# A change to a kernel

A Trainium2 kernel in Tile. Each change is traced through the code before it is run; then its result is given, and at the end why.

## The kernel

This version passes the check below.

~~~python
import math
from contextlib import ExitStack
import concourse.bass as bass
import concourse.tile as tile
from concourse import mybir
from concourse.masks import make_identity
from concourse._compat import with_exitstack
F32 = mybir.dt.float32
AF = mybir.ActivationFunctionType
ALU = mybir.AluOpType
P = 128
EPS = 1e-5
ALPHA = 0.2
NEG = -1000000000.0
MASKED = -1e30
MIN_INIT = 3e38
@with_exitstack
def kernel_body(
    ctx: ExitStack,
    tc: tile.TileContext,
    x: bass.AP,
    xt: bass.AP,
    adj: bass.AP,
    w: bass.AP,
    wt: bass.AP,
    a: bass.AP,
    wqt: bass.AP,
    wkt: bass.AP,
    wvt: bass.AP,
    wot: bass.AP,
    bq: bass.AP,
    bk: bass.AP,
    bv: bass.AP,
    bo: bass.AP,
    out: bass.AP,
):
    nc = tc.nc
    B, N, F = x.shape
    F1 = w.shape[1]
    H = 8
    D = F // H
    NB = N // P
    FC = F // P
    OC = F1 // P
    NP = H // 2
    SCALE = 1.0 / math.sqrt(D)
    assert math.frexp(SCALE)[0] == 0.5 and D == 64
    const = ctx.enter_context(tc.tile_pool(name="const", bufs=1))
    io = ctx.enter_context(tc.tile_pool(name="io", bufs=1))
    act = ctx.enter_context(tc.tile_pool(name="act", bufs=1))
    prob = ctx.enter_context(tc.tile_pool(name="prob", bufs=2))
    small = ctx.enter_context(tc.tile_pool(name="small", bufs=4))
    ps_s = ctx.enter_context(tc.tile_pool(name="ps_s", bufs=3, space=bass.MemoryType.PSUM))
    ps_t = ctx.enter_context(tc.tile_pool(name="ps_t", bufs=2, space=bass.MemoryType.PSUM))
    ps_m = ctx.enter_context(tc.tile_pool(name="ps_m", bufs=3, space=bass.MemoryType.PSUM))
    ident = const.tile([P, P], F32, name="ident")
    make_identity(nc, ident)
    eps = const.tile([P, 1], F32, name="eps")
    nc.gpsimd.memset(eps, EPS)
    w_sb = const.tile([P, FC, F1 + 1], F32, name="w_sb")
    wn_sb = const.tile([P, FC, P], F32, name="wn_sb")
    mask0 = const.tile([P, NB, N], F32, name="mask0")
    mask1 = const.tile([P, NB, N], F32, name="mask1")
    wq_sb = const.tile([P, FC, F], F32, name="wq_sb")
    wk_sb = const.tile([P, FC, F], F32, name="wk_sb")
    wv_sb = const.tile([P, FC, F], F32, name="wv_sb")
    wo_sb = const.tile([P, FC, F], F32, name="wo_sb")
    bq_sb = const.tile([P, FC], F32, name="bq_sb")
    bk_sb = const.tile([P, FC], F32, name="bk_sb")
    bv_sb = const.tile([P, F], F32, name="bv_sb")
    bo_sb = const.tile([P, F], F32, name="bo_sb")
    def load_x(b):
        xt_sb = io.tile([P, FC, N], F32, name=f"xt_{b}", tag="xt")
        nc.sync.dma_start(xt_sb, xt[b].rearrange("(c p) n -> p c n", p=P))
        x_sb = io.tile([P, NB, F], F32, name=f"x_{b}", tag="x")
        nc.sync.dma_start(x_sb, x[b].rearrange("(c p) f -> p c f", p=P))
        return xt_sb, x_sb
    nc.sync.dma_start(w_sb[:, :, :F1], w.rearrange("(c p) o -> p c o", p=P))
    loaded = {0: load_x(0)}
    wt_sb = prob.tile([P, OC, F], F32, name="wt_sb", tag="e", bufs=1)
    nc.scalar.dma_start(wt_sb, wt.rearrange("(c p) f -> p c f", p=P))
    a_sb = const.tile([P, OC, 2], F32, name="a_sb")
    nc.scalar.dma_start(a_sb, a)
    adj_sb = act.tile([P, NB, N], adj.dtype, name="adj_sb", tag="x1t")
    nc.scalar.dma_start(adj_sb, adj.rearrange("(c p) n -> p c n", p=P))
    for c in range(NB):
        nc.vector.tensor_scalar(
            mask0[:, c, :], adj_sb[:, c, :], -1.0, -NEG, ALU.add, ALU.mult
        )
        nc.vector.tensor_scalar(
            mask1[:, c, :], adj_sb[:, c, :], 0.0, MASKED, ALU.is_equal, ALU.mult
        )
    for dst, src in ((wq_sb, wqt), (wk_sb, wkt), (wv_sb, wvt), (wo_sb, wot)):
        nc.scalar.dma_start(dst, src.rearrange("(c p) d -> p c d", p=P))
    nc.gpsimd.dma_start(bq_sb, bq)
    nc.gpsimd.dma_start(bk_sb, bk)
    nc.gpsimd.dma_start(bv_sb, bv.partition_broadcast(P))
    nc.gpsimd.dma_start(bo_sb, bo.partition_broadcast(P))
    pa = ps_m.tile([P, FC, 2], F32, name="pa", tag="m")
    for c in range(FC):
        for o in range(OC):
            nc.tensor.matmul(
                pa[:, c, :],
                wt_sb[:, o, c * P : (c + 1) * P],
                a_sb[:, o, :],
                start=(o == 0),
                stop=(o == OC - 1),
            )
    nc.vector.tensor_copy(w_sb[:, :, F1 : F1 + 1], pa[:, :, 0:1])
    for c in range(FC):
        nc.vector.tensor_copy(wn_sb[:, c, :], pa[:, c, 1:2].to_broadcast([P, P]))
    def matmul_f(ps, lhs, rhs):
        for c in range(FC):
            nc.tensor.matmul(ps, lhs(c), rhs(c), start=(c == 0), stop=(c == FC - 1))
    def layernorm(z, name):
        stats = small.tile([P, NB, 6], F32, name=f"stats_{name}", tag="stats")
        mv = small.tile([P, NB, 2], F32, name=f"mv_{name}", tag="mv")
        for i in range(NB):
            nc.vector.bn_stats(stats[:, i, :], z[:, i, :])
            nc.vector.bn_aggr(mv[:, i, :], stats[:, i, :])
        rstd = small.tile([P, NB], F32, name=f"rstd_{name}", tag="rstd")
        nc.scalar.activation(rstd, mv[:, :, 1], AF.Sqrt, bias=eps)
        nc.vector.reciprocal(rstd, rstd)
        for i in range(NB):
            nc.vector.tensor_scalar(
                z[:, i, :],
                z[:, i, :],
                mv[:, i, 0:1],
                rstd[:, i : i + 1],
                ALU.subtract,
                ALU.mult,
            )
    def exp_rows(p, scores, mask, total, name):
        least = small.tile([P, 1], F32, name=f"least_{name}", tag="least")
        nc.vector.tensor_tensor_reduce(
            out=p,
            in0=scores,
            in1=mask,
            scale=-1.0,
            scalar=MIN_INIT,
            op0=ALU.add,
            op1=ALU.min,
            accum_out=least,
        )
        nc.scalar.activation(p, p, AF.Exp, bias=least, scale=-1.0, accum_out=total)
    def transpose_rows(dst, src, c, name, engine):
        pt = ps_t.tile([P, NB * P], F32, name=f"pt_{name}", tag="t")
        for i in range(NB):
            nc.tensor.transpose(
                pt[:, i * P : (i + 1) * P], src[:, i, c * P : (c + 1) * P], ident
            )
        if engine == "act":
            nc.scalar.copy(dst, pt)
        else:
            nc.vector.tensor_copy(dst, pt)
    st = {}
    def layer0_scores(b):
        xt_sb, x_sb = loaded[b]
        h_sb = act.tile([P, NB, F1 + 1], F32, name=f"h_{b}", tag="h")
        z = act.tile([P, NB, F], F32, name=f"x1_{b}", tag="x1")
        for i in range(NB):
            ph = ps_m.tile([P, F1 + 1], F32, name=f"ph_{b}_{i}", tag="m")
            matmul_f(
                ph, lambda c: xt_sb[:, c, i * P : (i + 1) * P], lambda c: w_sb[:, c, :]
            )
            nc.scalar.copy(h_sb[:, i, :], ph)
            nc.gpsimd.tensor_tensor(
                z[:, i, F1:], x_sb[:, i, F1:], h_sb[:, i, :F1], ALU.add
            )
        pn = ps_m.tile([P, N], F32, name=f"pn_{b}", tag="m")
        matmul_f(pn, lambda c: wn_sb[:, c, :], lambda c: xt_sb[:, c, :])
        e = prob.tile([P, NB, N], F32, name=f"e_{b}", tag="e", bufs=1)
        total = small.tile([P, NB], F32, name=f"tot0_{b}", tag="total", bufs=6)
        for i in range(NB):
            ei = e[:, i, :]
            nc.scalar.activation(ei, pn, AF.Identity, bias=h_sb[:, i, F1 : F1 + 1])
            nc.vector.scalar_tensor_tensor(ei, ei, ALPHA, ei, ALU.mult, ALU.max)
        for i in range(NB):
            exp_rows(e[:, i, :], e[:, i, :], mask0[:, i, :], total[:, i : i + 1], f"0_{b}_{i}")
        nc.vector.reciprocal(total, total)
        st["l0", b] = h_sb, z, e, total
    def layer0_values(b):
        x_sb = loaded.pop(b)[1]
        h_sb, z, e, total = st.pop(("l0", b))
        et = prob.tile([P, NB, N], F32, name=f"et_{b}", tag="pt")
        for j in range(NB):
            transpose_rows(et[:, j, :], e, j, f"e_{b}_{j}", "act" if j % 2 else "dve")
        for i in range(NB):
            po = ps_m.tile([P, F1], F32, name=f"po_{b}_{i}", tag="m")
            for j in range(NB):
                nc.tensor.matmul(
                    po,
                    et[:, j, i * P : (i + 1) * P],
                    h_sb[:, j, :F1],
                    start=(j == 0),
                    stop=(j == NB - 1),
                )
            nc.vector.scalar_tensor_tensor(
                z[:, i, :F1], po, total[:, i : i + 1], x_sb[:, i, :F1], ALU.mult, ALU.add
            )
        layernorm(z, f"0_{b}")
        if b + 1 < B:
            loaded[b + 1] = load_x(b + 1)
        res = act.tile([P, NB, F], F32, name=f"res_{b}", tag="res", bufs=2)
        for i in range(NB):
            nc.gpsimd.tensor_tensor(res[:, i, :], z[:, i, :], bo_sb, ALU.add)
        st["x1", b] = z
        st["res", b] = res
    def transpose_x1(b):
        z = st.pop(("x1", b))
        x1t = act.tile([P, FC, N], F32, name=f"x1t_{b}", tag="x1t")
        for c in range(FC):
            transpose_rows(x1t[:, c, :], z, c, f"x1_{b}_{c}", "act" if c % 2 else "dve")
        st["x1t", b] = x1t
    def project_qk(b, hp):
        x1t = st["x1t", b]
        cols = slice(hp * P, (hp + 1) * P)
        for what, w_t, bias in (("q", wq_sb, bq_sb), ("k", wk_sb, bk_sb)):
            ps = ps_m.tile([P, N], F32, name=f"p{what}_{b}_{hp}", tag="m")
            matmul_f(ps, lambda c: w_t[:, c, cols], lambda c: x1t[:, c, :])
            t = act.tile([P, N], F32, name=f"{what}_{b}_{hp}", tag=what, bufs=3)
            if what == "q":
                nc.vector.tensor_scalar(
                    t, ps, bias[:, hp : hp + 1], SCALE, ALU.add, ALU.mult
                )
            else:
                nc.scalar.activation(t, ps, AF.Identity, bias=bias[:, hp : hp + 1])
            st[what, b, hp] = t
    def project_v(b):
        x1t = st["x1t", b]
        v = act.tile([P, NB, F], F32, name=f"v_{b}", tag="v", bufs=2)
        for i in range(NB):
            ps = ps_m.tile([P, F], F32, name=f"pv_{b}_{i}", tag="m")
            matmul_f(
                ps, lambda c: x1t[:, c, i * P : (i + 1) * P], lambda c: wv_sb[:, c, :]
            )
            nc.vector.tensor_tensor(v[:, i, :], ps, bv_sb, ALU.add)
        st["v", b] = v
    def head_scores(b, hp):
        q, k = st.pop(("q", b, hp)), st.pop(("k", b, hp))
        heads = []
        for j in range(2):
            p = prob.tile([P, NB, N], F32, name=f"p_{b}_{hp}_{j}", tag="p", bufs=4)
            total = small.tile([P, NB], F32, name=f"tot_{b}_{hp}_{j}", tag="total", bufs=6)
            heads.append((p, total))
        for i in range(NB):
            for j, (p, total) in enumerate(heads):
                rows = slice(j * D, (j + 1) * D)
                ps = ps_s.tile([P, N], F32, name=f"ps_{b}_{hp}_{i}_{j}", tag="s")
                nc.tensor.matmul(
                    ps, q[rows, i * P : (i + 1) * P], k[rows, :], start=True, stop=True
                )
                exp_rows(
                    p[:, i, :], ps, mask1[:, i, :], total[:, i : i + 1], f"{b}_{hp}_{i}_{j}"
                )
        for p, total in heads:
            nc.vector.reciprocal(total, total)
            for i in range(NB):
                nc.vector.tensor_scalar(
                    p[:, i, :], p[:, i, :], total[:, i : i + 1], None, ALU.mult
                )
        st["p", b, hp] = [p for p, _ in heads]
    def head_values(b, hp):
        v = st["v", b]
        if hp == 0:
            st["ot", b] = act.tile([P, NP, N], F32, name=f"ot_{b}", tag="ot")
        pts = []
        for j, p in enumerate(st.pop(("p", b, hp))):
            pt = prob.tile([P, NB, N], F32, name=f"pt_{b}_{hp}_{j}", tag="pt")
            for c in range(NB):
                transpose_rows(
                    pt[:, c, :], p, c, f"p_{b}_{hp}_{j}_{c}", "act" if c % 2 else "dve"
                )
            pts.append(pt)
        po = ps_m.tile([P, N], F32, name=f"pav_{b}_{hp}", tag="m")
        for j, pt in enumerate(pts):
            head = 2 * hp + j
            for c in range(NB):
                nc.tensor.matmul(
                    po[j * D : (j + 1) * D, :],
                    v[:, c, head * D : (head + 1) * D],
                    pt[:, c, :],
                    start=(c == 0),
                    stop=(c == NB - 1),
                )
        nc.scalar.copy(st["ot", b][:, hp, :], po)
    def finish(b):
        ot, res = st.pop(("ot", b)), st.pop(("res", b))
        for i in range(NB):
            ps = ps_m.tile([P, F], F32, name=f"pf_{b}_{i}", tag="m")
            matmul_f(
                ps, lambda c: ot[:, c, i * P : (i + 1) * P], lambda c: wo_sb[:, c, :]
            )
            nc.vector.tensor_tensor(res[:, i, :], ps, res[:, i, :], ALU.add)
        layernorm(res, f"1_{b}")
        nc.sync.dma_start(out[b].rearrange("(c p) f -> p c f", p=P), res)
    layer0_scores(0)
    layer0_values(0)
    transpose_x1(0)
    project_v(0)
    project_qk(0, 0)
    before = None
    for b in range(B):
        more = b + 1 < B
        for hp in range(NP):
            head_scores(b, hp)
            if hp + 1 < NP:
                project_qk(b, hp + 1)
            if before is not None:
                head_values(*before)
            before = (b, hp)
            if hp == 0 and b > 0:
                finish(b - 1)
            if more:
                if hp == 0:
                    layer0_scores(b + 1)
                elif hp == 1:
                    layer0_values(b + 1)
                elif hp == 2:
                    transpose_x1(b + 1)
                else:
                    project_v(b + 1)
                    project_qk(b + 1, 0)
    head_values(*before)
    finish(B - 1)
def kernel(
    x,
    adj,
    L0_gnn_W,
    L0_gnn_a,
    L1_gnn_Wq,
    L1_gnn_bq,
    L1_gnn_Wk,
    L1_gnn_bk,
    L1_gnn_Wv,
    L1_gnn_bv,
    L1_gnn_Wo,
    L1_gnn_bo,
):
    import numpy as np
    import concourse.bacc as bacc
    from concourse.bass_utils import run_bass_kernel_spmd
    x, adj, W, a, Wq, bq, Wk, bk, Wv, bv, Wo, bo = (
        np.asarray(v)
        for v in (
            x, adj, L0_gnn_W, L0_gnn_a, L1_gnn_Wq, L1_gnn_bq, L1_gnn_Wk, L1_gnn_bk,
            L1_gnn_Wv, L1_gnn_bv, L1_gnn_Wo, L1_gnn_bo,
        )
    )
    laid_out = {
        "x": x,
        "xt": x.transpose(0, 2, 1),
        "adj": adj,
        "w": W,
        "wt": W.T,
        "a": a.reshape(2, -1, P).transpose(2, 1, 0),
        "wqt": Wq.T,
        "wkt": Wk.T,
        "wvt": Wv.T,
        "wot": Wo.T,
        "bq": bq.reshape(-1, P).T,
        "bk": bk.reshape(-1, P).T,
        "bv": bv,
        "bo": bo,
    }
    nc = bacc.Bacc("TRN2", target_bir_lowering=False, num_devices=1)
    arrays, args = {}, []
    for name, v in laid_out.items():
        v = np.ascontiguousarray(v)
        arrays[f"in_{name}_dram"] = v
        args.append(
            nc.dram_tensor(
                f"in_{name}_dram", v.shape, mybir.dt.from_np(v.dtype), kind="ExternalInput"
            ).ap()
        )
    args.append(nc.dram_tensor("out_0_dram", x.shape, F32, kind="ExternalOutput").ap())
    with tile.TileContext(nc) as tc:
        kernel_body(tc, *args)
    r = run_bass_kernel_spmd(nc, [arrays], core_ids=[0])
    return r.results[0]["out_0_dram"]
~~~

## The check

Each version is built for the chip and then run in the instruction-level simulator with its race detector on. The run must end, and the outputs must be finite and agree with the reference within bounds. A version can fail by a data race, a semaphore race, a deadlock, NaN or inf, wrong values, a read of memory that it has not written, or a refusal by the build. The simulator fills memory that was never written with NaN and refuses most reads of bytes that still belong to an earlier tile. Tile gives a tile its slot at its first write; tiles of one tag take their slots in the order in which the code first writes them, while other ready work may be reordered; a deadlock over slots is found when the kernel is built.

## Change 1, to the kernel above

~~~diff
--- before.py
+++ after.py
@@ -6,9 +6,11 @@
 from concourse.masks import make_identity
 from concourse._compat import with_exitstack
 F32 = mybir.dt.float32
+BF16 = mybir.dt.bfloat16
 AF = mybir.ActivationFunctionType
 ALU = mybir.AluOpType
 P = 128
+G = 32
 EPS = 1e-5
 ALPHA = 0.2
 NEG = -1000000000.0
@@ -50,52 +52,74 @@
     act = ctx.enter_context(tc.tile_pool(name="act", bufs=1))
     prob = ctx.enter_context(tc.tile_pool(name="prob", bufs=2))
     small = ctx.enter_context(tc.tile_pool(name="small", bufs=4))
-    ps_s = ctx.enter_context(tc.tile_pool(name="ps_s", bufs=3, space=bass.MemoryType.PSUM))
-    ps_t = ctx.enter_context(tc.tile_pool(name="ps_t", bufs=2, space=bass.MemoryType.PSUM))
-    ps_m = ctx.enter_context(tc.tile_pool(name="ps_m", bufs=3, space=bass.MemoryType.PSUM))
+    dram = ctx.enter_context(tc.tile_pool(name="dram", bufs=2, space=bass.MemoryType.DRAM))
+    ps_s = ctx.enter_context(tc.tile_pool(name="ps_s", bufs=4, space=bass.MemoryType.PSUM))
+    ps_m = ctx.enter_context(tc.tile_pool(name="ps_m", bufs=4, space=bass.MemoryType.PSUM))
+    ctx.enter_context(tc.manual_schedule(engines={mybir.EngineType.PE}))
     ident = const.tile([P, P], F32, name="ident")
     make_identity(nc, ident)
     eps = const.tile([P, 1], F32, name="eps")
     nc.gpsimd.memset(eps, EPS)
-    w_sb = const.tile([P, FC, F1 + 1], F32, name="w_sb")
-    wn_sb = const.tile([P, FC, P], F32, name="wn_sb")
-    mask0 = const.tile([P, NB, N], F32, name="mask0")
-    mask1 = const.tile([P, NB, N], F32, name="mask1")
+    w_sb = const.tile([P, FC, 2 + F1], F32, name="w_sb")
+    mask0 = const.tile([P, NB, N], BF16, name="mask0")
+    mask0t = const.tile([P, NB, N], BF16, name="mask0t")
+    mask1 = const.tile([P, NB, N], BF16, name="mask1")
     wq_sb = const.tile([P, FC, F], F32, name="wq_sb")
     wk_sb = const.tile([P, FC, F], F32, name="wk_sb")
     wv_sb = const.tile([P, FC, F], F32, name="wv_sb")
     wo_sb = const.tile([P, FC, F], F32, name="wo_sb")
     bq_sb = const.tile([P, FC], F32, name="bq_sb")
+    bqs_sb = const.tile([P, FC], F32, name="bqs_sb")
     bk_sb = const.tile([P, FC], F32, name="bk_sb")
-    bv_sb = const.tile([P, F], F32, name="bv_sb")
+    bv_sb = const.tile([P, FC], F32, name="bv_sb")
     bo_sb = const.tile([P, F], F32, name="bo_sb")
-    def load_x(b):
+    st = {}
+    def load_xt(b):
         xt_sb = io.tile([P, FC, N], F32, name=f"xt_{b}", tag="xt")
         nc.sync.dma_start(xt_sb, xt[b].rearrange("(c p) n -> p c n", p=P))
-        x_sb = io.tile([P, NB, F], F32, name=f"x_{b}", tag="x")
+        st["xt", b] = xt_sb
+    def load_x(b):
+        x_sb = io.tile([P, NB, F], F32, name=f"x_{b}", tag="x", bufs=3)
         nc.sync.dma_start(x_sb, x[b].rearrange("(c p) f -> p c f", p=P))
-        return xt_sb, x_sb
-    nc.sync.dma_start(w_sb[:, :, :F1], w.rearrange("(c p) o -> p c o", p=P))
-    loaded = {0: load_x(0)}
-    wt_sb = prob.tile([P, OC, F], F32, name="wt_sb", tag="e", bufs=1)
+        st["x1", b] = x_sb
+    nc.sync.dma_start(w_sb[:, :, 2:], w.rearrange("(c p) o -> p c o", p=P))
+    load_xt(0)
+    load_x(0)
+    wt_sb = prob.tile([P, OC, F], F32, name="wt_sb", tag="pt", bufs=1)
     nc.scalar.dma_start(wt_sb, wt.rearrange("(c p) f -> p c f", p=P))
     a_sb = const.tile([P, OC, 2], F32, name="a_sb")
     nc.scalar.dma_start(a_sb, a)
-    adj_sb = act.tile([P, NB, N], adj.dtype, name="adj_sb", tag="x1t")
+    adj_sb = prob.tile([P, NB, N], adj.dtype, name="adj_sb", tag="t", bufs=2)
     nc.scalar.dma_start(adj_sb, adj.rearrange("(c p) n -> p c n", p=P))
+    adjp_sb = prob.tile([P, NB, N], adj.dtype, name="adjp_sb", tag="t", bufs=2)
+    for g in range(4):
+        nc.scalar.dma_start(
+            adjp_sb[g * G : (g + 1) * G],
+            adj[g * P : (g + 1) * P].rearrange("(i q) n -> q i n", q=G),
+        )
+    maskf = prob.tile([P, NB, N], F32, name="maskf", tag="et", bufs=1)
     for c in range(NB):
         nc.vector.tensor_scalar(
-            mask0[:, c, :], adj_sb[:, c, :], -1.0, -NEG, ALU.add, ALU.mult
-        )
+            maskf[:, c, :], adj_sb[:, c, :], -1.0, -NEG, ALU.add, ALU.mult
+        )
+        nc.vector.tensor_copy(mask0[:, c, :], maskf[:, c, :])
+    for c in range(NB):
         nc.vector.tensor_scalar(
-            mask1[:, c, :], adj_sb[:, c, :], 0.0, MASKED, ALU.is_equal, ALU.mult
-        )
-    for dst, src in ((wq_sb, wqt), (wk_sb, wkt), (wv_sb, wvt), (wo_sb, wot)):
+            mask1[:, c, :].rearrange("p (g i q) -> p i g q", g=4, i=NB),
+            adjp_sb[:, c, :].rearrange("p (i g q) -> p i g q", g=4, i=NB),
+            0.0,
+            MASKED,
+            ALU.is_equal,
+            ALU.mult,
+        )
+    for dst, src in ((wv_sb, wvt), (wq_sb, wqt), (wk_sb, wkt), (wo_sb, wot)):
         nc.scalar.dma_start(dst, src.rearrange("(c p) d -> p c d", p=P))
     nc.gpsimd.dma_start(bq_sb, bq)
     nc.gpsimd.dma_start(bk_sb, bk)
-    nc.gpsimd.dma_start(bv_sb, bv.partition_broadcast(P))
+    with nc.allow_non_contiguous_dma(reason="512 numbers, once"):
+        nc.gpsimd.dma_start(bv_sb, bv.rearrange("(c p) -> p c", p=P))
     nc.gpsimd.dma_start(bo_sb, bo.partition_broadcast(P))
+    nc.vector.tensor_scalar(bqs_sb, bq_sb, SCALE, None, ALU.mult)
     pa = ps_m.tile([P, FC, 2], F32, name="pa", tag="m")
     for c in range(FC):
         for o in range(OC):
@@ -106,12 +130,19 @@
                 start=(o == 0),
                 stop=(o == OC - 1),
             )
-    nc.vector.tensor_copy(w_sb[:, :, F1 : F1 + 1], pa[:, :, 0:1])
-    for c in range(FC):
-        nc.vector.tensor_copy(wn_sb[:, c, :], pa[:, c, 1:2].to_broadcast([P, P]))
+    nc.vector.tensor_copy(w_sb[:, :, :2], pa)
+    for j in range(NB):
+        pm = ps_m.tile([P, N], F32, name=f"pm_{j}", tag="m")
+        for i in range(NB):
+            nc.tensor.transpose(
+                pm[:, i * P : (i + 1) * P], maskf[:, i, j * P : (j + 1) * P], ident
+            )
+        nc.scalar.copy(mask0t[:, j, :], pm)
     def matmul_f(ps, lhs, rhs):
         for c in range(FC):
             nc.tensor.matmul(ps, lhs(c), rhs(c), start=(c == 0), stop=(c == FC - 1))
+    def psum(name):
+        return ps_m.tile([P, N], F32, name=name, tag="m")
     def layernorm(z, name):
         stats = small.tile([P, NB, 6], F32, name=f"stats_{name}", tag="stats")
         mv = small.tile([P, NB, 2], F32, name=f"mv_{name}", tag="mv")
@@ -130,10 +161,9 @@
                 ALU.subtract,
                 ALU.mult,
             )
-    def exp_rows(p, scores, mask, total, name):
-        least = small.tile([P, 1], F32, name=f"least_{name}", tag="least")
+    def minus_max(out, scores, mask, least):
         nc.vector.tensor_tensor_reduce(
-            out=p,
+            out=out,
             in0=scores,
             in1=mask,
             scale=-1.0,
@@ -142,187 +172,271 @@
             op1=ALU.min,
             accum_out=least,
         )
-        nc.scalar.activation(p, p, AF.Exp, bias=least, scale=-1.0, accum_out=total)
-    def transpose_rows(dst, src, c, name, engine):
-        pt = ps_t.tile([P, NB * P], F32, name=f"pt_{name}", tag="t")
-        for i in range(NB):
-            nc.tensor.transpose(
-                pt[:, i * P : (i + 1) * P], src[:, i, c * P : (c + 1) * P], ident
-            )
-        if engine == "act":
-            nc.scalar.copy(dst, pt)
-        else:
-            nc.vector.tensor_copy(dst, pt)
-    st = {}
-    def layer0_scores(b):
-        xt_sb, x_sb = loaded[b]
-        h_sb = act.tile([P, NB, F1 + 1], F32, name=f"h_{b}", tag="h")
-        z = act.tile([P, NB, F], F32, name=f"x1_{b}", tag="x1")
-        for i in range(NB):
-            ph = ps_m.tile([P, F1 + 1], F32, name=f"ph_{b}_{i}", tag="m")
-            matmul_f(
-                ph, lambda c: xt_sb[:, c, i * P : (i + 1) * P], lambda c: w_sb[:, c, :]
-            )
-            nc.scalar.copy(h_sb[:, i, :], ph)
-            nc.gpsimd.tensor_tensor(
-                z[:, i, F1:], x_sb[:, i, F1:], h_sb[:, i, :F1], ALU.add
-            )
-        pn = ps_m.tile([P, N], F32, name=f"pn_{b}", tag="m")
-        matmul_f(pn, lambda c: wn_sb[:, c, :], lambda c: xt_sb[:, c, :])
-        e = prob.tile([P, NB, N], F32, name=f"e_{b}", tag="e", bufs=1)
-        total = small.tile([P, NB], F32, name=f"tot0_{b}", tag="total", bufs=6)
-        for i in range(NB):
-            ei = e[:, i, :]
-            nc.scalar.activation(ei, pn, AF.Identity, bias=h_sb[:, i, F1 : F1 + 1])
-            nc.vector.scalar_tensor_tensor(ei, ei, ALPHA, ei, ALU.mult, ALU.max)
-        for i in range(NB):
-            exp_rows(e[:, i, :], e[:, i, :], mask0[:, i, :], total[:, i : i + 1], f"0_{b}_{i}")
-        nc.vector.reciprocal(total, total)
-        st["l0", b] = h_sb, z, e, total
-    def layer0_values(b):
-        x_sb = loaded.pop(b)[1]
-        h_sb, z, e, total = st.pop(("l0", b))
-        et = prob.tile([P, NB, N], F32, name=f"et_{b}", tag="pt")
+    def transpose_blocks(t, i, src):
+        nc.vector.transpose(
+            t[:, :, :, i, :].rearrange("p r c q -> p c r q"),
+            src.rearrange("p (c r k) -> p c r k", r=4, k=G),
+        )
+    def move_one(dst, t):
+        for g in range(4):
+            for r in range(4):
+                nc.sync.dma_start(
+                    dst[r * G : (r + 1) * G, g], t[g * G : (g + 1) * G, r]
+                )
+    def move_pair(dst, t):
+        for g in range(4):
+            for r in range(4):
+                nc.sync.dma_start(
+                    dst[r * G : (r + 1) * G, g], t[g * G : (g + 1) * G, r]
+                )
+    def l0_project(b, i):
+        if i == 0:
+            h_sb = act.tile([P, NB, F1 + 3], F32, name=f"h_{b}", tag="h")
+            nc.gpsimd.memset(h_sb[:, :, F1 + 2 :], 1.0)
+            st["h", b] = h_sb
+        xt_sb, h_sb, z = st["xt", b], st["h", b], st["x1", b]
+        ph = ps_m.tile([P, 2 + F1], F32, name=f"ph_{b}_{i}", tag="m")
+        matmul_f(ph, lambda c: xt_sb[:, c, i * P : (i + 1) * P], lambda c: w_sb[:, c, :])
+        nc.scalar.copy(h_sb[:, i, : F1 + 2], ph)
+        nc.gpsimd.tensor_tensor(
+            z[:, i, F1:], z[:, i, F1:], h_sb[:, i, 2 : F1 + 2], ALU.add
+        )
+    def l0_maxima(b):
+        h_sb = st["h", b]
+        d = dram.tile([P, NB, 2], F32, name=f"d_att_{b}", tag="datt")
+        nc.sync.dma_start(d, h_sb[:, :, :2])
+        rows = io.tile([P, 3, N], F32, name=f"rows_{b}", tag="xt")
+        row = rows[:, :2].rearrange("p a (n i k) -> p (a n) i k", i=NB, k=2)
+        nc.gpsimd.dma_start(row, d.partition_broadcast(P))
+        least = small.tile([P, NB], F32, name=f"least0_{b}", tag="least0", bufs=2)
+        for i in range(NB):
+            e = prob.tile([P, N], F32, name=f"e_{b}_{i}", tag="p", bufs=6)
+            nc.scalar.activation(
+                e.rearrange("p (i n) -> p i n", i=NB),
+                row[:, :, :, 1].rearrange("p n i -> p i n"),
+                AF.Prelu,
+                bias=h_sb[:, i, 0:1],
+                alpha=ALPHA,
+            )
+            minus_max(e, e, mask0[:, i, :], least[:, i : i + 1])
+        dl = dram.tile([P, NB], F32, name=f"d_least_{b}", tag="dleast")
+        nc.sync.dma_start(dl, least)
+        et = prob.tile([P, NB, N], F32, name=f"et_{b}", tag="et", bufs=1)
         for j in range(NB):
-            transpose_rows(et[:, j, :], e, j, f"e_{b}_{j}", "act" if j % 2 else "dve")
-        for i in range(NB):
-            po = ps_m.tile([P, F1], F32, name=f"po_{b}_{i}", tag="m")
-            for j in range(NB):
-                nc.tensor.matmul(
-                    po,
-                    et[:, j, i * P : (i + 1) * P],
-                    h_sb[:, j, :F1],
-                    start=(j == 0),
-                    stop=(j == NB - 1),
-                )
-            nc.vector.scalar_tensor_tensor(
-                z[:, i, :F1], po, total[:, i : i + 1], x_sb[:, i, :F1], ALU.mult, ALU.add
-            )
+            nc.scalar.activation(
+                et[:, j, :].rearrange("p (i n) -> p i n", i=NB),
+                row[:, :, :, 0].rearrange("p n i -> p i n"),
+                AF.Prelu,
+                bias=h_sb[:, j, 1:2],
+                alpha=ALPHA,
+            )
+            nc.gpsimd.tensor_tensor(et[:, j, :], et[:, j, :], mask0t[:, j, :], ALU.add)
+        st["l0", b] = et, dl, rows
+    def l0_weights(b):
+        et, dl, rows = st["l0", b]
+        row = rows[:, 2].rearrange("p (n i) -> p n i", i=NB)
+        nc.gpsimd.dma_start(row, dl.partition_broadcast(P))
+        for j in range(NB):
+            e = et[:, j, :].rearrange("p (i n) -> p i n", i=NB)
+            nc.vector.tensor_tensor(e, e, row.rearrange("p n i -> p i n"), ALU.add)
+            nc.scalar.activation(et[:, j, :], et[:, j, :], AF.Exp)
+    def l0_values(b, i):
+        h_sb, z = st["h", b], st["x1", b]
+        et = st["l0", b][0]
+        po = ps_m.tile([P, F1 + 1], F32, name=f"po_{b}_{i}", tag="m")
+        for j in range(NB):
+            nc.tensor.matmul(
+                po,
+                et[:, j, i * P : (i + 1) * P],
+                h_sb[:, j, 2:],
+                start=(j == 0),
+                stop=(j == NB - 1),
+            )
+        inv = small.tile([P, 1], F32, name=f"inv0_{b}_{i}", tag="inv0", bufs=2)
+        nc.vector.reciprocal(inv, po[:, F1:])
+        nc.vector.scalar_tensor_tensor(
+            z[:, i, :F1], po[:, :F1], inv, z[:, i, :F1], ALU.mult, ALU.add
+        )
+    def l0_end(b):
+        z = st["x1", b]
         layernorm(z, f"0_{b}")
-        if b + 1 < B:
-            loaded[b + 1] = load_x(b + 1)
-        res = act.tile([P, NB, F], F32, name=f"res_{b}", tag="res", bufs=2)
-        for i in range(NB):
-            nc.gpsimd.tensor_tensor(res[:, i, :], z[:, i, :], bo_sb, ALU.add)
-        st["x1", b] = z
-        st["res", b] = res
-    def transpose_x1(b):
-        z = st.pop(("x1", b))
-        x1t = act.tile([P, FC, N], F32, name=f"x1t_{b}", tag="x1t")
-        for c in range(FC):
-            transpose_rows(x1t[:, c, :], z, c, f"x1_{b}_{c}", "act" if c % 2 else "dve")
+        t = prob.tile([P, 4, FC, NB, G], F32, name=f"x1t_b_{b}", tag="et", bufs=1)
+        for i in range(NB):
+            transpose_blocks(t, i, z[:, i, :])
+        x1t = act.tile([P, 4, FC, NB, G], F32, name=f"x1t_{b}", tag="x1t", bufs=2)
+        move_one(x1t, t)
         st["x1t", b] = x1t
-    def project_qk(b, hp):
+        for i in range(NB):
+            nc.gpsimd.tensor_tensor(z[:, i, :], z[:, i, :], bo_sb, ALU.add)
+    def project(b, hp, what):
         x1t = st["x1t", b]
         cols = slice(hp * P, (hp + 1) * P)
-        for what, w_t, bias in (("q", wq_sb, bq_sb), ("k", wk_sb, bk_sb)):
-            ps = ps_m.tile([P, N], F32, name=f"p{what}_{b}_{hp}", tag="m")
-            matmul_f(ps, lambda c: w_t[:, c, cols], lambda c: x1t[:, c, :])
-            t = act.tile([P, N], F32, name=f"{what}_{b}_{hp}", tag=what, bufs=3)
-            if what == "q":
-                nc.vector.tensor_scalar(
-                    t, ps, bias[:, hp : hp + 1], SCALE, ALU.add, ALU.mult
+        w_t = wq_sb if what == "q" else wk_sb
+        ps = psum(f"p{what}_{b}_{hp}")
+        matmul_f(
+            ps,
+            lambda c: w_t[:, c, cols],
+            lambda c: x1t[:, :, c].rearrange("p g i q -> p g (i q)"),
+        )
+        t = act.tile([P, N], F32, name=f"{what}_{b}_{hp}", tag=what, bufs=2)
+        if what == "q":
+            nc.scalar.activation(
+                t, ps, AF.Identity, bias=bqs_sb[:, hp : hp + 1], scale=SCALE
+            )
+        else:
+            nc.scalar.activation(t, ps, AF.Identity, bias=bk_sb[:, hp : hp + 1])
+        st[what, b, hp] = t
+    def project_v(b, i):
+        x1t = st["x1t", b]
+        v = act.tile([P, F], F32, name=f"v_{b}_{i}", tag="v", bufs=6)
+        ps = psum(f"pv_{b}_{i}")
+        matmul_f(
+            ps,
+            lambda c: x1t[:, i, c].rearrange("p i q -> p (i q)"),
+            lambda c: wv_sb[:, c, :],
+        )
+        nc.scalar.copy(v, ps)
+        st["v", b, i] = v
+    def head_scores(b, hp, i):
+        q, k = st["q", b, hp], st["k", b, hp]
+        if i == 0:
+            st["t", b, hp] = prob.tile(
+                [P, 4, 2, FC, NB, G], F32, name=f"t_{b}_{hp}", tag="t", bufs=2
+            )
+            st["tot", b, hp] = small.tile(
+                [P, 2, NB], F32, name=f"tot_{b}_{hp}", tag="total", bufs=3
+            )
+        t, total = st["t", b, hp], st["tot", b, hp]
+        pss = []
+        for j in range(2):
+            rows = slice(j * D, (j + 1) * D)
+            ps = ps_s.tile([P, N], F32, name=f"ps_{b}_{hp}_{i}_{j}", tag="s")
+            nc.tensor.matmul(
+                ps, q[rows, i * P : (i + 1) * P], k[rows, :], start=True, stop=True
+            )
+            pss.append(ps)
+        pp = []
+        for j in range(2):
+            name = f"{b}_{hp}_{i}_{j}"
+            p = prob.tile([P, N], F32, name=f"p_{name}", tag="p", bufs=6)
+            least = small.tile([P, 1], F32, name=f"least_{name}", tag="least", bufs=6)
+            minus_max(p, pss[j], mask1[:, i, :], least)
+            nc.scalar.activation(
+                p, p, AF.Exp, bias=least, scale=-1.0, accum_out=total[:, j, i : i + 1]
+            )
+            pp.append(p)
+        for j in range(2):
+            transpose_blocks(t[:, :, j], i, pp[j])
+        if i == NB - 1:
+            nc.vector.reciprocal(total, total)
+            d = dram.tile([2, P, NB], F32, name=f"d_tot_{b}_{hp}", tag="dtot")
+            nc.sync.dma_start(d.rearrange("j p i -> p j i"), total)
+            inv = act.tile([P, P, NB], F32, name=f"inv_{b}_{hp}", tag="row", bufs=2)
+            for j in range(2):
+                nc.gpsimd.dma_start(
+                    inv[j * D : (j + 1) * D], d[j].partition_broadcast(D)
                 )
-            else:
-                nc.scalar.activation(t, ps, AF.Identity, bias=bias[:, hp : hp + 1])
-            st[what, b, hp] = t
-    def project_v(b):
-        x1t = st["x1t", b]
-        v = act.tile([P, NB, F], F32, name=f"v_{b}", tag="v", bufs=2)
-        for i in range(NB):
-            ps = ps_m.tile([P, F], F32, name=f"pv_{b}_{i}", tag="m")
-            matmul_f(
-                ps, lambda c: x1t[:, c, i * P : (i + 1) * P], lambda c: wv_sb[:, c, :]
-            )
-            nc.vector.tensor_tensor(v[:, i, :], ps, bv_sb, ALU.add)
-        st["v", b] = v
-    def head_scores(b, hp):
-        q, k = st.pop(("q", b, hp)), st.pop(("k", b, hp))
-        heads = []
-        for j in range(2):
-            p = prob.tile([P, NB, N], F32, name=f"p_{b}_{hp}_{j}", tag="p", bufs=4)
-            total = small.tile([P, NB], F32, name=f"tot_{b}_{hp}_{j}", tag="total", bufs=6)
-            heads.append((p, total))
-        for i in range(NB):
-            for j, (p, total) in enumerate(heads):
-                rows = slice(j * D, (j + 1) * D)
-                ps = ps_s.tile([P, N], F32, name=f"ps_{b}_{hp}_{i}_{j}", tag="s")
-                nc.tensor.matmul(
-                    ps, q[rows, i * P : (i + 1) * P], k[rows, :], start=True, stop=True
-                )
-                exp_rows(
-                    p[:, i, :], ps, mask1[:, i, :], total[:, i : i + 1], f"{b}_{hp}_{i}_{j}"
-                )
-        for p, total in heads:
-            nc.vector.reciprocal(total, total)
-            for i in range(NB):
-                nc.vector.tensor_scalar(
-                    p[:, i, :], p[:, i, :], total[:, i : i + 1], None, ALU.mult
-                )
-        st["p", b, hp] = [p for p, _ in heads]
+            st["inv", b, hp] = inv
+            pt = prob.tile([P, 4, 2, FC, NB, G], F32, name=f"pt_{b}_{hp}", tag="pt", bufs=1)
+            move_pair(pt, st.pop(("t", b, hp)))
+            st["pt", b, hp] = pt
     def head_values(b, hp):
-        v = st["v", b]
-        if hp == 0:
-            st["ot", b] = act.tile([P, NP, N], F32, name=f"ot_{b}", tag="ot")
-        pts = []
-        for j, p in enumerate(st.pop(("p", b, hp))):
-            pt = prob.tile([P, NB, N], F32, name=f"pt_{b}_{hp}_{j}", tag="pt")
-            for c in range(NB):
-                transpose_rows(
-                    pt[:, c, :], p, c, f"p_{b}_{hp}_{j}_{c}", "act" if c % 2 else "dve"
-                )
-            pts.append(pt)
-        po = ps_m.tile([P, N], F32, name=f"pav_{b}_{hp}", tag="m")
-        for j, pt in enumerate(pts):
-            head = 2 * hp + j
-            for c in range(NB):
+        pt, inv = st.pop(("pt", b, hp)), st.pop(("inv", b, hp))
+        po = psum(f"pav_{b}_{hp}")
+        for c in range(NB):
+            for j in range(2):
+                head = 2 * hp + j
                 nc.tensor.matmul(
                     po[j * D : (j + 1) * D, :],
-                    v[:, c, head * D : (head + 1) * D],
-                    pt[:, c, :],
+                    st["v", b, c][:, head * D : (head + 1) * D],
+                    pt[:, :, j, c, :, :].rearrange("p g i q -> p g (i q)"),
                     start=(c == 0),
                     stop=(c == NB - 1),
                 )
-        nc.scalar.copy(st["ot", b][:, hp, :], po)
-    def finish(b):
-        ot, res = st.pop(("ot", b)), st.pop(("res", b))
-        for i in range(NB):
-            ps = ps_m.tile([P, F], F32, name=f"pf_{b}_{i}", tag="m")
-            matmul_f(
-                ps, lambda c: ot[:, c, i * P : (i + 1) * P], lambda c: wo_sb[:, c, :]
-            )
-            nc.vector.tensor_tensor(res[:, i, :], ps, res[:, i, :], ALU.add)
-        layernorm(res, f"1_{b}")
-        nc.sync.dma_start(out[b].rearrange("(c p) f -> p c f", p=P), res)
-    layer0_scores(0)
-    layer0_values(0)
-    transpose_x1(0)
-    project_v(0)
-    project_qk(0, 0)
+        ot = act.tile([P, N], F32, name=f"ot_{b}_{hp}", tag="ot", bufs=5)
+        nc.vector.tensor_tensor(
+            ot.rearrange("p (g i q) -> p g i q", g=4, i=NB),
+            po.rearrange("p (g i q) -> p g i q", g=4, i=NB),
+            inv.rearrange("p (g q) i -> p g i q", g=4),
+            ALU.mult,
+        )
+        st["ot", b, hp] = ot
+    def finish(b, i):
+        z = st["x1", b]
+        ps = psum(f"pf_{b}_{i}")
+        matmul_f(
+            ps, lambda c: st["ot", b, c][:, i * P : (i + 1) * P], lambda c: wo_sb[:, c, :]
+        )
+        nc.vector.tensor_tensor(z[:, i, :], ps, z[:, i, :], ALU.add)
+        if i == NB - 1:
+            layernorm(z, f"1_{b}")
+            nc.sync.dma_start(out[b].rearrange("(c p) f -> p c f", p=P), z)
+    def qk(b, hp):
+        project(b, hp, "q")
+        project(b, hp, "k")
+    for i in range(NB):
+        l0_project(0, i)
+    load_xt(1)
+    load_x(1)
+    l0_maxima(0)
+    pb = psum("pb")
+    matmul_f(pb, lambda c: bv_sb[:, c : c + 1].to_broadcast([P, P]), lambda c: wo_sb[:, c, :])
+    nc.vector.tensor_tensor(bo_sb, pb, bo_sb, ALU.add)
+    l0_weights(0)
+    for i in range(NB):
+        l0_values(0, i)
+    l0_end(0)
+    qk(0, 0)
+    project_v(0, 0)
+    project_v(0, 1)
     before = None
     for b in range(B):
         more = b + 1 < B
         for hp in range(NP):
-            head_scores(b, hp)
-            if hp + 1 < NP:
-                project_qk(b, hp + 1)
+            head_scores(b, hp, 0)
+            head_scores(b, hp, 1)
+            if hp == 0 and more:
+                for i in range(NB):
+                    l0_project(b + 1, i)
+                l0_maxima(b + 1)
+            elif hp == 1:
+                project_v(b, 3)
+                if b + 2 < B:
+                    load_xt(b + 2)
+                if more:
+                    for i in range(NB):
+                        l0_values(b + 1, i)
+            elif hp == 2 and b > 0:
+                for i in range(1, NB):
+                    finish(b - 1, i)
+            elif hp == 3 and more:
+                qk(b + 1, 0)
+            head_scores(b, hp, 2)
+            head_scores(b, hp, 3)
             if before is not None:
                 head_values(*before)
             before = (b, hp)
-            if hp == 0 and b > 0:
-                finish(b - 1)
-            if more:
-                if hp == 0:
-                    layer0_scores(b + 1)
-                elif hp == 1:
-                    layer0_values(b + 1)
-                elif hp == 2:
-                    transpose_x1(b + 1)
-                else:
-                    project_v(b + 1)
-                    project_qk(b + 1, 0)
+            if hp == 0:
+                qk(b, 1)
+                if more:
+                    l0_weights(b + 1)
+                project_v(b, 2)
+            elif hp == 1:
+                if more:
+                    l0_end(b + 1)
+                qk(b, 2)
+                if b > 0:
+                    finish(b - 1, 0)
+            elif hp == 2:
+                qk(b, 3)
+                if b + 2 < B:
+                    load_x(b + 2)
+            elif more:
+                project_v(b + 1, 0)
+                project_v(b + 1, 1)
     head_values(*before)
-    finish(B - 1)
+    for i in range(NB):
+        finish(B - 1, i)
 def kernel(
     x,
     adj,
~~~

### Trace

1. The diff, hunk by hunk.
   - Constants: adds `BF16` and `G = 32`.
   - Pools: `ps_t` goes, `ps_s` and `ps_m` get 4 buffers each, a DRAM pool with 2 is added, and PE is put under `manual_schedule`.
   - Constant tiles: `w_sb` gets 2+F1 columns, masks become bf16, `mask0t` and `bqs_sb` are new, `bv_sb` becomes [P, FC], and `wn_sb` goes.
   - Loads: `load_xt` uses tag "xt" (bufs 1) and `load_x` uses tag "x" (bufs 3). `wt_sb` moves to "pt", `adj_sb` and `adjp_sb` to "t", `maskf` to "et".
   - Mask building: a permuted `mask1`, and PE transposes of `maskf`.
   - Helpers: `minus_max`, `transpose_blocks` (VectorE 32×32), and 16 DMAs in each of `move_one` and `move_pair`.
   - Layer 0: `l0_project`, `l0_maxima` (tile `rows`, tag "xt"), `l0_weights`, `l0_values`, `l0_end`.
   - Layer 1: `project`, `project_v`, `head_scores`, `head_values`, `finish`, with 1/total applied after the value matmul.
   - Driver: a new prologue and a new interleaving.

2. Shapes. `D == 64` and `H = 8` give F = 512. `z[:, i, F1:]` plus an F1-wide operand gives F1 = 256, so OC = 2 and FC = 4. `ps` of [P, N] must fit one bank, and the 32-blocks of `mask1` with g=4, i=NB need N = 512, so NB = 4. B is not printed; the prologue's `load_xt(1)` presumes at least 2.

3. PSUM. Four slots "s" plus four slots "m" make 8 banks of 2 KiB, all that a partition has. `ph` takes 258·4 = 1032 bytes, `po` 257·4 = 1028, the rest at most 2048. Each fits one bank.

4. SBUF bytes per partition.
   - const: 512 + 32 + 4128 + 3·4096 + 4·8192 + 4·32 + 2048 + 32 = 51936.
   - io: xt max(8192, 6144) = 8192, x 3·8192, sum 32768.
   - act: h 4160, x1t 16384, q 4096, k 4096, v 12288, row 4096, ot 10240, sum 55360.
   - prob: pt 16384, t 32768, et 8192, p 12288, sum 69632.
   - small: stats 384, mv 128, rstd 128, least0 64, least 192, inv0 64, total 96, sum 1056.
   - Total 210752. The Trainium skill's SBUF page gives about 208 KiB usable, 212992 bytes. It fits with about 2,100 bytes left.

5. Is the attention row laid out correctly? `d` is [P, NB, 2], so its flat order is n·8 + i·2 + k. `rows[:, :2].rearrange("p a (n i k) -> p (a n) i k", i=NB, k=2)` has n = 64 per a, so 128 × 4 × 2, matching the broadcast. Column 0 is the first product of `a`, and `pa` is copied whole to `w_sb[:, :, :2]`, so columns 0 and 1 of `h` are the two terms. `bias=h_sb[:, i, 0:1]` with `row[..., 1]` is right for e, and the opposite pair is right for the transposed `et`. `least` is minus the maximum and is added in `l0_weights`, whose sign agrees.

6. Is the ones column written before `l0_values` reads `h_sb[:, j, 2:]`? `h` has F1+3 columns; the scalar copy fills 0..F1+1 and `nc.gpsimd.memset(h_sb[:, :, F1 + 2 :], 1.0)` fills the last. The 257 columns read are all written, and column F1 of `po` is the row sum.

7. Do the block moves cover `t`? `transpose_blocks` writes, on group g of partitions, [r, c, i, q] for row 32g+q and column c·128+r·32+partition offset. The DMA puts `t[g*G:(g+1)*G, r]` at partitions r·32, slot g, so the partition is the column within chunk c and the free position is (g, i, q). For `x1t[:, :, c]` the order (g, i, q) permutes tokens: position g·128+i·32+q is token i·128+g·32+q. `x1t[:, i, c]` in `project_v` takes group g=i. `mask1` is permuted the same way on rows by `adjp_sb` and on columns by the rearranged output. The permutation is undone in `head_values` by reading only `po`'s final order: key blocks and `v` blocks share the permuted order, while the query positions pass through a second transposition (g, i, q), which is its inverse because both indices range over 4. The result is in original order for `finish`.

8. Tag "xt" in the prologue. It has one slot, since `io` has `bufs=1` and neither `xt_sb` nor `rows` gives its own count. The first writes, in code order, are `load_xt(0)` (xt_0), then `load_xt(1)` (xt_1), then inside `l0_maxima(0)` `nc.gpsimd.dma_start(row, d.partition_broadcast(P))` (rows_0). The order within a tag is fixed, so rows_0 may get the slot only once xt_1 is released.

9. When is xt_1 released? Its readers are the matmuls of `l0_project(1, i)`, with `xt_sb[:, c, i * P : (i + 1) * P]`. They stand in the loop at b = 0, hp = 0, after `head_scores(0, 0, 0)` and `head_scores(0, 0, 1)`. Could they run earlier? PE is under `manual_schedule`, whose body is not shown; if it keeps program order they cannot. The verdict need not rest on that: their outputs `ph_1_i` have tag "m", behind `po_0_i`, `pq_0_0`, `pk_0_0` and `pv_0_0` in first-write order.

10. What does `po_0_0` need? Its matmul reads `et`, which is written by `AF.Prelu` on `row[:, :, :, 0]`, that is, from rows_0. So rows_0 waits for xt_1's release, that for `ph_1_i`, those for `po_0_i`, those for `et`, and `et` for rows_0. This is a closed ring over slots. Does another slot break it? A second "xt" buffer is nowhere given, so nothing does.

11. The steady state for contrast. At b = 0, hp = 0 `l0_maxima(1)` takes rows_1 after xt_1, `l0_weights(1)` is its last reader at the end of hp = 0, and `load_xt(2)` comes at hp = 1. That order is xt_1, rows_1, xt_2, each released before the next. Only the prologue places `load_xt(1)` ahead of rows_0.

12. Other tags, briefly. "et": maskf, et_0, x1t_b_0, et_1 go in order with each consumed first. "x" has three slots; x_2 is loaded at b = 0, hp = 2 while x_0 and x_1 live. "pt" holds wt_sb, read only by `pa`, before pt_0_0. "q" and "k" with two slots take the next pair after the scores of the one before. No second ring appears there.

13. Weighing. Sizes, layouts and values hold on the printed lines. The ring on the single "xt" slot depends on no timing: xt_1 holds it while rows_0, on the path to xt_1's readers, waits. It is expected to be found when slots are assigned at build time, before any run, as a deadlock. What remains uncertain is an operand refusal while tracing, of which no printed line gives a sign.

Verdict before the run: it deadlocks (chance of passing: 4 in 100).

### Result

The version deadlocked.

~~~text
DeadlockException: Deadlock detected!
Tile h_1_382 (needed by I-383, InstMemset from kernel.py::195) is waiting for a slot of tag 'h' of pool 'act' (bufs=1); all of that tag's slots are held by h_0_172.
Tile x_3_1457 (needed by I-1458, InstDMACopy from kernel.py::83) is waiting for a slot of tag 'x' of pool 'io' (bufs=3); all of that tag's slots are held by x_0_103, x_1_204, x_2_817.
Tile rows_0_208 (needed by I-209, InstDMACopy from kernel.py::210) is waiting for a slot of tag 'xt' of pool 'io' (bufs=1); all of that tag's slots are held by xt_1_202.
If the tiles on a line above must be live at the same time, raise bufs= for their tag or give some of them another tag.
  line 491, in kernel: with tile.TileContext(nc) as tc:
~~~

## Trying a fix

Steps 8 to 11 found this: rows_0_208 waits for the one 'xt' slot, held by xt_1_202. h_1_382 behind h_0_172, and x_3_1457 behind x_0_103, x_1_204, x_2_817, are downstream. `load_xt(1)` must follow `l0_weights(0)`; bufs=2 would overrun the roughly 2,100 free bytes.

~~~diff
--- before.py
+++ after.py
@@ -377,5 +377,4 @@
     for i in range(NB):
         l0_project(0, i)
-    load_xt(1)
     load_x(1)
     l0_maxima(0)
@@ -384,4 +383,5 @@
     nc.vector.tensor_tensor(bo_sb, pb, bo_sb, ALU.add)
     l0_weights(0)
+    load_xt(1)
     for i in range(NB):
         l0_values(0, i)
~~~

The tag's order becomes xt_0, rows_0, xt_1, rows_1, each released by work that does not need its successor. No space is added. h_1 follows `l0_values(0)`, and x_3 follows the last `finish(0, i)`. The single "pt" slot makes `move_pair` for pt_0_1 wait for `head_values(0, 0)`, which does not need it, so that closes no ring. The remaining risk is a value, race or operand fault that the build never reached. Chance of passing: 82 in 100.

The patched version stopped with an error in the simulator.

~~~text
NotImplementedError: the simulator doesn't model ACTIVATE function Prelu
~~~

### A second try, on top of the first

The first try's fault is gone: the build finished and the run began, where a fault that the deadlock had hidden shows. The message says that the simulator does not model ACTIVATE function Prelu. The change brings `AF.Prelu` with `alpha=ALPHA` to two places in `l0_maxima`: the write of `e` for the row minima, and the write of `et[:, j, :]` for the weights. The message names no line, and mending only one would leave the other. A repair has to supply bias first, then the larger of s and 0.2·s, which is the same leaky slope. The kernel before the change did this with `AF.Identity` and the bias, then `scalar_tensor_tensor` with `ALU.mult` and `ALU.max`, in place. Both places take that pair, before the mask is added, so `least` and the exponent still come from the same scores.

~~~diff
--- before.py
+++ after.py
@@ -215,8 +215,8 @@
                 e.rearrange("p (i n) -> p i n", i=NB),
                 row[:, :, :, 1].rearrange("p n i -> p i n"),
-                AF.Prelu,
+                AF.Identity,
                 bias=h_sb[:, i, 0:1],
-                alpha=ALPHA,
-            )
+            )
+            nc.vector.scalar_tensor_tensor(e, e, ALPHA, e, ALU.mult, ALU.max)
             minus_max(e, e, mask0[:, i, :], least[:, i : i + 1])
         dl = dram.tile([P, NB], F32, name=f"d_least_{b}", tag="dleast")
@@ -227,7 +227,9 @@
                 et[:, j, :].rearrange("p (i n) -> p i n", i=NB),
                 row[:, :, :, 0].rearrange("p n i -> p i n"),
-                AF.Prelu,
+                AF.Identity,
                 bias=h_sb[:, j, 1:2],
-                alpha=ALPHA,
+            )
+            nc.vector.scalar_tensor_tensor(
+                et[:, j, :], et[:, j, :], ALPHA, et[:, j, :], ALU.mult, ALU.max
             )
             nc.gpsimd.tensor_tensor(et[:, j, :], et[:, j, :], mask0t[:, j, :], ALU.add)
~~~

Both instructions stood in the passing kernel with these operations, and max(0.2·s, s) equals the leaky slope for either sign. No tile is added, so the roughly 2,100 free bytes and every slot order stay; VectorE gets eight more instructions a batch, all on tiles already written. What remains is later code that has not run yet: the block transposes with rearranged outputs, the many moves, and the permuted mask. Their index arithmetic holds, so a pass is likelier than not. Chance of passing: 80 in 100.

The patched version passed the check.

The run confirms both mends together in the simulator: the prologue order and the replacement for `AF.Prelu`. The patched version was not run on a chip. It cures the deadlock and keeps the change, giving up the earlier prefetch of `xt_1` and the leaky slope in one ScalarE instruction. The second message shows a gap in the simulator, not a wrong slope; the second mend forms the same slope from functions that the simulator models. The first try's "must follow `l0_weights(0)`" is too strict: the slot order only needs `load_xt(1)` to come after the first write of `rows_0`, which is in `l0_maxima(0)`. In the second try, "the row minima" fits only the negated, masked scores: `least` holds minus the row maximum.

## Why change 1 failed

The deciding rule, that the tiles of one tag take its slots in the order of their first writes in the code, comes from the check's statement. Before the change, tag "xt" held nothing but the `xt` tiles, and `load_x(b + 1)` stood in `layer0_values(b)`, after every reader of the tile before. The change put `rows` on that tag too, which makes the place of a prefetch matter.

The second fault has another rule: the check needs a simulator model of every activation function used.

On a chip. The build stops while the instructions are being ordered, so no program exists and nothing reaches a chip.

The trace in hindsight. Steps 8 to 10 decided it, and they hold. Step 11 rightly cleared the loop's own order, and the pass bears that out. Recounted, two sentences off the path to the verdict do not hold as written. Step 12 says that "q" and "k" take the next pair after the scores of the one before, but at hp = 3 `qk(b + 1, 0)` stands before `head_scores(b, hp, 2)`; the two slots still suffice, since the pair of hp = 2 is done by then. Step 2's N = 512 is right, but the `mask1` pattern with g=4, i=NB gives 32-blocks for any NB; the load of `adjp_sb`, which puts four blocks of 32 rows into its NB places, is what fixes NB = 4.

Step 12 leaves out tag "h", a wait downstream of the ring. Step 4's total of 210752 bytes comes out again. Step 9 avoided leaning on the unseen body of `manual_schedule`. The result settles step 13's doubt about a refusal while tracing, since the build had reached slot assignment. `x_3` shows at least four batches, where step 2 could infer only two.

The trace read `AF.Prelu` in step 5 for its operands and did not ask whether the simulator models it. That fault came after the deadlock, so it did not touch the verdict. The patched version's pass agrees with the layouts of steps 5 to 7.

To carry over. When a change puts a new tile on a tag or hoists a prefetch, list the tag's first writes in code order, prologue included, and check that each tile's last reader can run without needing the tile that waits for its slot; with one slot that is the next tile of the tag. Note each function that the change uses for the first time: a stop at build time hides whether the simulator models it.
